# A change to a kernel

A Trainium2 kernel in raw Bass. Each change is traced through the code before it is run; then its result is given, and at the end why.

## The inputs

The reference program's inputs, by name, type and shape:

~~~text
x: float32 [16, 128, 128]
ctx_2048: float32 [16, 128, 256]
itok_Bx1_68_817: int32 [16, 1]
mask_BxS2_if0: int32 [16, 128]
mask_BxS2_fk1: float32 [16, 128]
g_xattn: float32 [4]
g_ffn: float32 [4]
L0_xattn_b: float32 [128]
L0_ffn_Wg: float32 [8, 128]
L0_ffn_bg: float32 [8]
L0_ffn_W1: float32 [8, 512, 128]
L0_ffn_b1: float32 [8, 512]
L0_ffn_W3: float32 [8, 512, 128]
L0_ffn_b3: float32 [8, 512]
L0_ffn_W2: float32 [8, 128, 512]
L0_ffn_b2: float32 [8, 128]
L1_xattn_W_in: float32 [128, 128]
L1_xattn_b_in: float32 [128]
L1_xattn_g_res: float32 [128]
L1_xattn_g_init: float32 [256]
L1_ffn_w1_w: float32 [512, 128]
L1_ffn_w1_s: float32 [512]
L1_ffn_w2_w: float32 [512, 128]
L1_ffn_w2_s: float32 [512]
L1_ffn_h1_w: float32 [512, 512]
L1_ffn_h1_s: float32 [512]
L1_ffn_h2_w: float32 [512, 512]
L1_ffn_h2_s: float32 [512]
L1_ffn_w3_w: float32 [128, 512]
L1_ffn_w3_s: float32 [128]
L2_xattn_W_src: float32 [256, 256]
L2_xattn_b_src: float32 [256]
L2_xattn_W_tgt: float32 [128, 128]
L2_xattn_b_tgt: float32 [128]
L2_xattn_W_out: float32 [128, 256]
L2_xattn_b_out: float32 [128]
L2_ffn_Wg: float32 [128, 8]
L2_ffn_bg: float32 [8]
L2_ffn_W1: float32 [8, 128, 512]
L2_ffn_b1: float32 [8, 512]
L2_ffn_W2: float32 [8, 512, 128]
L2_ffn_b2: float32 [8, 128]
L2_ffn_gamma: float32 [128]
L2_ffn_beta: float32 [128]
L3_xattn_w_qkv: float32 [384, 128]
L3_xattn_w_proj: float32 [128, 128]
L3_xattn_b_proj: float32 [128]
L3_ffn_router_w: float32 [128, 8]
L3_ffn_router_b: float32 [8]
L3_ffn_we_gate: float32 [8, 128, 128]
L3_ffn_we_up: float32 [8, 128, 128]
L3_ffn_we_down: float32 [8, 128, 128]
~~~

## The kernel

This version passes the check below. Parts that the changes do not touch are left out, as marked.

~~~python
from contextlib import ExitStack
import numpy as np
import concourse.bass as bass
from concourse import mybir
F32 = mybir.dt.float32
F32R = mybir.dt.float32r
I32 = mybir.dt.int32
U32 = mybir.dt.uint32
ALU = mybir.AluOpType
ACT = mybir.ActivationFunctionType
AX = mybir.AxisListType
NBAT = 16
# ... lines 13 to 23 left out
CP_COLS = [("ident", 128), ("tri", 128), ("dec", 128), ("iota", 128), ("ones", 128), ("iop", 1),
           ("kx", 1), ("qx", 1), ("before", 128), ("ecol", 128), ("first", 8), ("i128", 1), ("i32", 1)]
def places(cols):
    at, out = 0, {}
    for name, n in cols:
        out[name] = (at, at + n)
        at += n
    return out, at
WSP, WSN = places(WS_COLS)
VCP, VCN = places(VC_COLS)
BRP, BRN = places(BR_COLS)
CPP, CPN = places(CP_COLS)
# ... lines 36 to 69 left out
class Kernel:
    def __init__(self, nc, ctx, A, out):
# ... lines 72 to 76 left out
        self.SA, self.SB = (ctx.enter_context(nc.psum_tensor(f"banks{i}", [128, 1024], F32)) for i in range(2))
        self.PS = [t[:, 512 * i:512 * i + 512] for t in (self.SA, self.SB) for i in range(2)] + \
                  [ctx.enter_context(nc.psum_tensor(f"bank{i}", [128, 512], F32)) for i in range(4, 8)]
# ... lines 80 to 86 left out
        self.VC = sb(ctx, "VC", [128, VCN])
        self.BR = sb(ctx, "BR", [128, BRN])
        self.CP = sb(ctx, "CP", [128, CPN])
        self.RAW = sb(ctx, "RAW", [128, 2, RAWN])
        self.TG = sb(ctx, "TG", [128, 8])
        self.MK = sb(ctx, "MK", [128, NBAT])
        self.W = sb(ctx, "WGT", [128, 2, 16])
        self.PI = sb(ctx, "PI", [128, 2, 16], U32)
        self.Y = sb(ctx, "Y", [128, 3, 128])
        self.ST = sb(ctx, "ST", [128, 9, 32])
        self.RS = sb(ctx, "RS", [128, 9, 8])
        self.HALF = sb(ctx, "HALF", [128, 8])
        self.EXPB = sb(ctx, "EXPB", [128, 16])
        self.GB = sb(ctx, "GB", [128, 2, 128])
        self.ident = self.cp("ident")
        self.raw_in = [self.sig("raw0_loaded"), self.sig("raw1_loaded")]
        self.raw_freed = {}
    def sb(self, stack, name, shape, dt=F32):
        return stack.enter_context(self.nc.sbuf_tensor(name, shape, dt))
    def features(self, stack, tag):
        self.XTh, self.XTl = (self.sb(stack, f"XT{n}{tag}", [128, 2048], F32R) for n in "hl")
    def cp(self, n):
        return self.CP[:, CPP[n][0]:CPP[n][1]]
    def vc(self, n, i=0, k=1):
        a = VCP[n][0]
        return self.VC[:, a + i:a + i + k]
    def br(self, n):
        return self.BR[:, BRP[n][0]:BRP[n][1]]
    def ws(self, hi, n, a=0, b=None):
        s, e = WSP[n]
        return (self.WSh if hi else self.WSl)[:, s + a:(s + b if b is not None else e)]
    def wt(self, n, a=0, b=None):
        s, e = WSP[n]
        return self.WS[:, s + a:(s + b if b is not None else e)]
    def end_phase(self, counts):
        nc = self.nc
        self.phases += 1
        for e in (nc.tensor, nc.scalar, nc.vector, nc.gpsimd):
            e.drain().then_inc(self.phase_end.sem, 1)
        for e in (nc.tensor, nc.scalar, nc.vector, nc.gpsimd, nc.sync):
            e.wait_ge(self.phase_end.sem, 4 * self.phases)
        for name, n in counts.items():
            self.sig.done(name, n)
    def three(self, pe, out, ah, al, bh, bl, start=True, stop=True):
# ... lines 131 to 136 stand in the diff
        return i
    def sp_raw(self, i, src, n):
        sp = self.nc.sync
        if i >= 2:
            sp.wait_ge(*self.raw_freed[i - 2])
        sp.dma_start(self.RAW[:, i % 2, 0:n], src).then_inc(self.raw_in[i % 2].sem, 16)
    def raw(self, i):
        return self.RAW[:, i % 2, :]
    def raw_ready(self, i):
        return self.raw_in[i % 2](16 * (i // 2 + 1))
    def setup(self):
        nc, A, sig = self.nc, self.A, self.sig
        sp, act, dve, pool, pe = nc.sync, nc.scalar, nc.vector, nc.gpsimd, nc.tensor
        dv = self.dv
        self.SQ = SQ = self.sb(self.ctx, "SQ", [128, 4, NBAT])
        LI = self.sb(self.ctx, "LI", [128, NBAT], I32)
        CTX, X, BR, VC = self.CTX, self.X, self.BR, self.VC
        sp.dma_start(X[:, 0:4, :], A["x"][:, 0:4, :]).then_inc(sig("x0").sem, 16)
        sp.dma_start(self.CP[:, :], A["cpack"]).then_inc(sig("cp").sem, 16)
        act.dma_start(LI[:, :], A["lens"]).then_inc(sig("lens").sem, 16)
        act.dma_start(CTX[:, 0:4, :], A["ctx"][:, 0:4, :]).then_inc(sig("ctx0").sem, 16)
        act.dma_start(BR[:, :], A["brow"].to_broadcast([128, BRN])).then_inc(sig("br").sem, 16)
        pool.memset(self.HALF[:, :], -0.5)
        pool.memset(self.EXPB[:, :], float(np.exp(np.float64(1.0)))).then_inc(sig("consts").sem, 1)
        dve.wait_ge(*sig("lens")(16))
        dve.tensor_copy(SQ[:, 1, :], LI[:, :]).then_inc(sig("lens_f").sem, 1)
        pe.wait_ge(*sig("cp")(16))
        pe.wait_ge(*sig("lens_f")(1))
        pe.matmul(self.PS[7][:, 0:16], self.cp("tri"), SQ[:, 1, :], start=True, stop=True).then_inc(sig("ends").sem, 1)
    def dve_stats(self, slot, aps):
        dve, st = self.nc.vector, self.ST[:, slot, :]
        for i, ap in enumerate(aps):
            dve.bn_stats(st[:, 8 + 6 * i:14 + 6 * i], ap).then_inc(*self.dv.up())
        for i in range(len(aps)):
            dve.wait_ge(self.dv.sem, self.dv.n - len(aps) + 1 + i)
            ins = dve.bn_aggr(st[:, 2 * i:2 * i + 2], st[:, 8 + 6 * i:14 + 6 * i])
        ins.then_inc(self.sig("stats").sem, 1)
    def pool_rsqrt(self, n, slot, k, rms=False, over=1.0):
        pool, rs = self.nc.gpsimd, self.RS[:, slot, :]
        mul, add = (1.0 + LN_EPS, LN_EPS * LN_EPS) if rms else (over, over * LN_EPS)
        mv = self.ST[:, slot, 0:2 * k].rearrange("p (b c) -> p b c", c=2)
        pool.wait_ge(*self.sig("stats")(n))
        pool.tensor_scalar(rs[:, 0:k], mv[:, :, 1], mul, add, ALU.mult, ALU.add).then_inc(*self.po.up())
        pool.wait_ge(*self.po.now())
        pool.tensor_tensor(rs[:, 0:k], rs[:, 0:k], self.HALF[:, 0:k], ALU.pow).then_inc(self.sig("rsqrt").sem, 1)
    def dve_normal(self, n, slot, i, dst, src):
        dve = self.nc.vector
        dve.wait_ge(*self.sig("rsqrt")(n))
        return dve.tensor_scalar(dst, src, self.ST[:, slot, 2 * i:2 * i + 1], self.RS[:, slot, i:i + 1],
                                 ALU.subtract, ALU.mult)
    def pool_normal(self, n, slot, over, dst, src):
        pool, po, rs, mv = self.nc.gpsimd, self.po, self.RS[:, slot, :], self.ST[:, slot, 0:2]
        pool.wait_ge(*self.sig("stats")(n))
        pool.tensor_scalar(rs[:, 1:2], mv[:, 0:1], -1.0, 1.0, ALU.mult, ALU.mult).then_inc(*po.up())
        pool.tensor_scalar(rs[:, 0:1], mv[:, 1:2], over, over * LN_EPS, ALU.mult, ALU.add).then_inc(*po.up())
        pool.wait_ge(*po.now())
        pool.tensor_tensor(rs[:, 0:1], rs[:, 0:1], self.HALF[:, 0:1], ALU.pow).then_inc(*po.up())
# ... lines 194 to 199 stand in the diff
        self.NH = 128 // HD
        self.NG = self.NH // 4
        self.W = 128 * self.NG
        self.P = self.NH * NB // 8
        self.WO = 32 * self.NH
        sb = K.sb
        self.QT = sb(st, f"QT{tag}", [128, 4, self.W])
        self.NM = sb(st, f"NM{tag}", [128, 4, self.NH])
        self.NMT = sb(st, f"NMT{tag}", [self.NH, 2, 128])
        self.EE = sb(st, f"EE{tag}", [128, 2, 2 * self.P, 512])
        self.VV = sb(st, f"VV{tag}", [128, NV, self.WO])
        self.OT = sb(st, f"OT{tag}", [128, 2, self.WO + extra])
        self.ON = sb(st, f"ON{tag}", [128, 2, 160])
    def rows(self, ap):
        return ap.rearrange("p (h r) -> p h r", r=32)
    def constant_rows(self, eng, dst, n, col):
        one = self.K.cp("ones").unsqueeze(1).to_broadcast([128, n, 128])
        return eng.tensor_scalar(dst.rearrange("p (n k) -> p n k", k=128), one, col, 1.0, ALU.mult, ALU.mult)
    def init(self, eng, col):
        K = self.K
        eng.wait_ge(*K.sig("cp")(16))
        self.constant_rows(eng, self.QT[:, :, :].rearrange("p i w -> p (i w)"), 4 * self.NG, col).then_inc(K.sig("qc").sem, 1)
    def init_values(self):
        pool, K, HD, po = self.K.nc.gpsimd, self.K, self.HD, self.K.po
        pool.memset(self.VV[:, :, :], 0.0).then_inc(*po.up())
        pool.wait_ge(*po.now())
        v = self.VV[:, :, :].rearrange("p i (h r) -> p (i h) r", r=32)
        pool.memset(v[:, :, HD:HD + 1], 1.0).then_inc(K.sig("sums_made").sem, 1)
        pool.wait_ge(*K.sig("sums_made")(1))
    def act_values(self):
        act, K, HD, n = self.K.nc.scalar, self.K, self.HD, self.NV * self.WO // 128
        ones = K.cp("ones")
        act.activation(self.VV[:, :, :].rearrange("p i (n r) -> p (i n) r", r=128), ones.unsqueeze(1).to_broadcast([128, n, 128]),
                       ACT.Copy, scale=0.0).then_inc(*K.ac.up())
        act.wait_ge(*K.ac.now())
        v = self.VV[:, :, :].rearrange("p i (h r) -> p (i h) r", r=32)
        act.copy(v[:, :, HD:HD + 1], ones[:, 0:4 * n].unsqueeze(2)).then_inc(K.sig("sums_made").sem, 1)
    def counts(self):
        n, f = NBAT, NBAT * self.P
        return {"qc": 1, "sums_made": 1, "s1": f, "m1": f, "nm_turned": n, "nmt": n, "s2": f, "ee": f, "pv": n, "ot": n, "o_turned": n,
                "on": n, "part": self.parted} | {f"q{i}": 16 * 4 for i in range(4)} | {f"qm{i}": 16 * 4 for i in range(4)}
    parted = 0
    def fills(self, n):
        return self.P * n
    def places(self, p, i):
        if self.NB == 2:
            return [(2 * (p // 2) + i, 2 * (p % 2) + m // 2, m % 2) for m in range(4)]
        if self.NG == 2:
            return [(2 * (m // 2) + i, m % 2, 0) for m in range(4)]
        return [(2 * p + i, m, 0) for m in range(4)]
# ... lines 250 to 261 left out
    def sp_queries(self, b, src):
        return self.sp_rows(self.QT[0:128:self.step, b % 4, :], src, self.K.sig(f"q{b % 4}").sem)
    def sp_largest(self, b):
        sp, sig = self.K.nc.sync, self.K.sig
        sp.wait_ge(*sig("nmt")(b + 1))
        row = self.QT[31:128:32, b % 4, :]
        sp.dma_start(row.rearrange("u (g q) -> u g q", g=self.NG), self.NMT[:, b % 2, :]).then_inc(sig(f"qm{b % 4}").sem, 16)
    def queries_in(self, b):
        return self.K.sig(f"q{b % 4}")(16 * (b // 4 + 1))
    def largest_in(self, b):
        return self.K.sig(f"qm{b % 4}")(16 * (b // 4 + 1))
    def pool_values(self, slot, src, mult):
        pool = self.K.nc.gpsimd
        return pool.tensor_scalar(self.rows(self.VV[:, slot, :])[:, :, 0:self.HD],
                                  src.rearrange("p (h d) -> p h d", d=self.HD), mult, 1.0, ALU.mult, ALU.mult)
    def turn(self, T, src, n):
        pe = self.K.nc.tensor
        for g in range(n):
            ins = pe.transpose(T[:, 128 * g:128 * g + 128], src[:, 128 * g:128 * g + 128], self.K.ident)
        return ins
    def pe_largest(self, b, T):
        pe, sig = self.K.nc.tensor, self.K.sig
        pe.wait_ge(*sig("m1")(self.fills(b + 1)))
        return pe.transpose(T[0:self.NH, :], self.NM[:, b % 4, :], self.K.ident)
    def pe_scores(self, p, b1, moving, b3, keys):
        pe, sig, K = self.K.nc.tensor, self.K.sig, self.K
        do1, do3 = 0 <= b1 < NBAT, 0 <= b3 < NBAT
        n1, n3 = self.fills(b1) + p, self.fills(b3) + p
        if do1:
            if p == 0:
                pe.wait_ge(*self.queries_in(b1))
                self.pe_keys_in(b1)
            if n1 >= 1:
                pe.wait_ge(*sig("m1")(n1))
        if do3:
            if p == 0:
                pe.wait_ge(*self.largest_in(b3))
            if n3 >= 1:
                pe.wait_ge(*sig("ee")(n3))
        wide = 128 * self.NB
        for m in range(4):
            if self.NG == 2 and m == 2 and (do1 or do3):
                ins.then_inc(sig("part").sem, 1)
# ... lines 305 to 310 stand in the diff
                    out = K.SA[:, 512 * i + 128 * m:512 * i + 128 * m + wide]
                    if self.NB == 2:
                        out = out.rearrange("p (a k) -> p a k", a=2)
                    ins = pe.matmul(out, self.QT[r, b1 % 4, 128 * g:128 * g + 128], moving(r, 128 * g), start=True, stop=True)
                if m + self.NB == 4:
                    ins.then_inc(sig("s1").sem, 1)
            if do3:
                for i in range(2):
                    u, g, kb = self.places(p, i)[m]
                    u = (u + 2) % 4
                    r = slice(32 * u, 32 * u + 32)
                    ins = pe.matmul(K.SB[:, 512 * i + 128 * m:512 * i + 128 * m + 128], keys(kb, r, 128 * g),
                                    self.QT[r, b3 % 4, 128 * g:128 * g + 128], start=True, stop=True)
                if m == 3:
                    ins.then_inc(sig("s2").sem, 1)
    def pe_values(self, b, slots, h0, h1):
        pe, sig, NB = self.K.nc.tensor, self.K.sig, self.NB
        pe.wait_ge(*sig("ee")(self.fills(b + 1)))
        for g in range(h0 // 4, h1 // 4):
            for kb in range(NB):
                for u in range(4):
                    h = 4 * g + u
                    ins = pe.matmul(self.K.PS[4][32 * u:32 * u + 32, 128 * g:128 * g + 128],
                                    self.VV[:, slots[kb], 32 * h:32 * h + 32], self.weights(b, h, kb), start=(kb == 0),
                                    stop=(kb == NB - 1))
        return ins
    def pe_out(self, b, T):
        pe, sig = self.K.nc.tensor, self.K.sig
        pe.wait_ge(*sig("ot")(b + 1))
        self.turn(T, self.OT[:, b % 2, 0:self.WO], self.NH // 4).then_inc(sig("o_turned").sem, 1)
    def act_largest(self, b, T):
        act, sig = self.K.nc.scalar, self.K.sig
        act.wait_ge(*sig("nm_turned")(b + 1))
        if b >= 2:
            act.wait_ge(*self.largest_in(b - 2))
        return act.copy(self.NMT[:, b % 2, :], T[0:self.NH, :])
    def act_exp(self, b, p):
        act, sig = self.K.nc.scalar, self.K.sig
        if p == 0 and b >= 2:
            act.wait_ge(*sig("pv")(b - 1))
        act.wait_ge(*sig("s2")(self.fills(b) + p + 1))
        act.activation(self.EE[:, b % 2, 2 * p:2 * p + 2, :].rearrange("p i k -> p (i k)"), self.K.SB[:, :],
                       ACT.Exp).then_inc(sig("ee").sem, 1)
    def act_gather(self, b):
        act, sig = self.K.nc.scalar, self.K.sig
        act.wait_ge(*sig("pv")(b + 1))
        if b >= 2:
            act.wait_ge(*sig("o_turned")(b - 1))
        act.copy(self.OT[:, b % 2, 0:self.WO], self.K.PS[4][:, 0:self.WO]).then_inc(sig("ot").sem, 1)
    def dve_max(self, b, p):
        dve, sig, src = self.K.nc.vector, self.K.sig, self.K.SA[:, :]
        nm = self.NM[:, b % 4, :]
        if p == 0 and b >= 4:
            dve.wait_ge(*sig("nm_turned")(b - 3))
        if self.NB == 2:
            out = nm.rearrange("p (u g) -> p u g", u=4)[:, 2 * (p // 2):2 * (p // 2) + 2, 2 * (p % 2):2 * (p % 2) + 2]
            src = src.rearrange("p (i g k) -> p i g k", i=2, g=2)
        elif self.NG == 2:
            out = nm.rearrange("p (a i g) -> p i a g", a=2, i=2)
            src = src.rearrange("p (i a g k) -> p i a g k", i=2, a=2, g=2)
        else:
            out, src = nm[:, 8 * p:8 * p + 8], src.rearrange("p (m k) -> p m k", m=8)
        dve.wait_ge(*sig("s1")(self.fills(b) + p + 1))
        dve.tensor_reduce(out, src, AX.X, ALU.max, negate=True).then_inc(sig("m1").sem, 1)
    def dve_out(self, b, T):
        dve, sig, dv, NH, HD = self.K.nc.vector, self.K.sig, self.K.dv, self.NH, self.HD
        o3 = self.rows(T[:, 0:self.WO])
        on = self.ON[:, b % 2, :]
        rc = on[:, 128:128 + NH].unsqueeze(2)
        dve.wait_ge(*sig("o_turned")(b + 1))
        dve.reciprocal(rc, o3[:, :, HD:HD + 1]).then_inc(*dv.up())
        dve.wait_ge(*dv.now())
        dve.tensor_tensor(on[:, 0:128].rearrange("p (h d) -> p h d", d=HD), o3[:, :, 0:HD],
                          rc.to_broadcast([128, NH, HD]), ALU.mult).then_inc(sig("on").sem, 1)
    def pe_keys_in(self, b):
        raise NotImplementedError
class Heads0(Heads):
    def pe_keys_in(self, b):
        pe, sig = self.K.nc.tensor, self.K.sig
        pe.wait_ge(*sig(f"keys_in{b // 4}")(16))
        if b == 0:
            pe.wait_ge(*sig("key_masks")(16 * 4))
        if b % 4 == 0 and b >= 4:
            pe.wait_ge(*sig("key_masks")(16 * (b + 4)))
class Heads2(Heads):
    def pe_keys_in(self, b):
        pe, sig = self.K.nc.tensor, self.K.sig
        pe.wait_ge(*sig(f"keys_in{b % 4}")(16 * (b // 4 + 1)))
# ... lines 399 to 404 stand in the diff
        if b % 4 == 0:
            pe.wait_ge(*sig(f"context_in{b // 4}")(16))
class Attn0:
    LAST = NBAT + 3
    def __init__(self, K, st, early):
        self.K, self.early = K, early
        self.BMT = K.sb(st, "BMT0", [16, 2, 128])
        self.IT = K.sb(st, "IT0", [16, 1], I32)
        self.ITF = K.sb(st, "ITF0", [16, 1])
        self.B0 = K.sb(st, "B00", [16, 128])
        self.XN = K.sb(st, "XN0", [128, 2, 128])
        self.QC = K.sb(st, "QC0", [128, 2, 128])
        self.EQ, self.SC = (K.sb(st, n, [128, 512]) for n in ("EQ", "SC"))
        self.CB = self.UU = self.EQ
        self.MT = self.SC
        self.H = Heads0(K, st, "0", 8, 1, 4)
        self.KT = K.sb(st, "KT0", [128, 8, 512])
        self.keys_constant(K.nc.vector, 0)
    def keys_constant(self, eng, g):
        K = self.K
        if g < 2:
            eng.wait_ge(*K.sig("cp")(16))
        self.H.constant_rows(eng, self.KT[:, 4 * g:4 * g + 4, :].rearrange("p b k -> p (b k)"), 16, K.cp("kx")).then_inc(K.sig(f"kx{g}").sem, 1)
    def counts(self):
        n = NBAT
        return self.H.counts() | {"stats": n, "xn1": n, "x_turned": n, "qcc": n, "vv": n, "x_done": n,
                                  "key_masks": 16 * 16} | {f"kx{i}": 1 for i in range(2)} | \
            {"bm": 1, "itok": 16, "b0": 16} | {f"{n}{i}": 16 for n in ("x", "ctx") for i in range(1, 4)} | \
            {f"dep{n}": 4 for n in ("", "_eq", "_count", "_cb", "_sc", "_mix", "_mt", "_uu", "_sum", "_ms", "_rs")} | {f"keys_in{i}": 16 for i in range(4)}
    @staticmethod
    def stage(s):
        return (s - 1) // 3, (s - 1) % 3
    def sp_keys(self, g):
        K, sig, sp = self.K, self.K.sig, self.K.nc.sync
        if g < 2:
            sp.wait_ge(*sig(f"kx{g}")(1))
        else:
            sp.wait_ge(*sig("s2")(self.H.fills(4 * g - 4)))
        c = 4 * g % 8
        sp.dma_start(self.KT[0:128:4, c:c + 4, :], K.A["keys"][:, 4 * g:4 * g + 4, :]).then_inc(sig(f"keys_in{g}").sem, 16)
    def sp_masks(self, b0, b1):
        K, sig, sp = self.K, self.K.sig, self.K.nc.sync
        for u in range(4):
# ... lines 448 to 451 left out
        K, H, sig, sp = self.K, self.H, self.K.sig, self.K.nc.sync
# ... lines 453 to 488 left out
    def pe(self):
        K, H, sig, pe = self.K, self.H, self.K.sig, self.K.nc.tensor
        A, B, C = (K.PS[i][:, :] for i in (5, 6, 7))
        read_a, read_b, read_c = [], [], [sig("bidx")(1)]
        for s in range(0, self.LAST + 1):
            b1, b2, b3, b4 = s - 1, s - 2, s - 3, s - 4
            keys = lambda kb, r, c: self.KT[r, b3 % 8, c:c + 128]
            moving = lambda r, c: self.KT[r, b1 % 8, c:c + 128]
            H.pe_scores(0, b1, moving, b3, keys)
            if s < NBAT:
# ... lines 499 to 501 left out
                pe.transpose(A[:, 0:128], self.XN[:, s % 2, :], K.ident).then_inc(sig("x_turned").sem, 1)
# ... lines 503 to 513 left out
            H.pe_scores(1, b1, moving, b3, keys)
# ... lines 515 to 520 left out
            if 0 <= g < NGRP:
# ... lines 522 to 531 left out
                else:
                    pe.wait_ge(*sig("dep_mt")(g + 1))
                    pe.wait_ge(*sig("dep_uu")(g + 1))
                    for i in range(4):
                        c = slice(128 * i, 128 * i + 128)
# ... lines 537 to 541 left out
        K, H, sig, act = self.K, self.H, self.K.sig, self.K.nc.scalar
# ... lines 543 to 569 left out
        K, sig, dve, dv = self.K, self.K.sig, self.K.nc.vector, self.K.dv
# ... lines 571 to 579 left out
        K, H, sig, dve, dv = self.K, self.H, self.K.sig, self.K.nc.vector, self.K.dv
# ... lines 581 to 621 left out
        K, sig, dve, dv, SQ = self.K, self.K.sig, self.K.nc.vector, self.K.dv, self.K.SQ
# ... lines 623 to 629 left out
        K, sig, pool, po = self.K, self.K.sig, self.K.nc.gpsimd, self.K.po
# ... lines 631 to 646 left out
    def dve_depool_start(self, g):
        K, sig, dve, dv = self.K, self.K.sig, self.K.nc.vector, self.K.dv
        st, rs = K.ST[:, 4, :], K.RS[:, 4, :]
        cols = [(4 * g + i, slice(128 * i, 128 * i + 128)) for i in range(4)]
# ... lines 651 to 662 left out
        K, sig, dve, dv = self.K, self.K.sig, self.K.nc.vector, self.K.dv
# ... lines 664 to 677 left out
        K, sig, dve = self.K, self.K.sig, self.K.nc.vector
# ... lines 679 to 685 left out
    def dve_depool(self, g, part):
        K, sig, dve, dv = self.K, self.K.sig, self.K.nc.vector, self.K.dv
        rs = K.RS[:, 4, :]
        cols = [(4 * g + i, slice(128 * i, 128 * i + 128)) for i in range(4)]
# ... lines 690 to 709 left out
        K, sig, pool = self.K, self.K.sig, self.K.nc.gpsimd
# ... lines 711 to 716 left out
        K, H, sig, pool = self.K, self.H, self.K.sig, self.K.nc.gpsimd
# ... lines 718 to 740 left out
class Features:
    def __init__(self, K, XB, banks):
        self.K, self.XB, self.banks = K, XB, banks
    def dve_normal(self, g, n, slot):
        K = self.K
# ... lines 746 to 749 left out
        K, pe = self.K, self.K.nc.tensor
# ... lines 751 to 753 left out
        K, act = self.K, self.K.nc.scalar
        act.wait_ge(*K.sig("xn_turned")(n))
        act.copy(K.XTh[:, 512 * g:512 * g + 512], T).then_inc(K.sig("xt_hi").sem, 1)
    def dve_lo(self, n, g, T):
        K, dve, c = self.K, self.K.nc.vector, slice(512 * g, 512 * g + 512)
        dve.wait_ge(*K.sig("xt_hi")(n))
        dve.tensor_tensor(K.XTl[:, c], T, K.XTh[:, c].bitcast(F32), ALU.subtract).then_inc(K.sig("xt_lo").sem, 1)
class Early:
    def __init__(self, K, st, tag, raw0, src, WN, parts, behind, bank):
        self.K, self.raw0, self.src, self.WN, self.parts = K, raw0, src, WN, parts
# ... lines 764 to 766 left out
        self.T = K.PS[bank][:, :]
        self.stats_at = {4 * g + 3 + behind: g for g in range(3)}
        self.turn_at = {16: 0, 17: 1, 14 + behind: 2}
    def part(self, k):
        return slice(k * self.WN // self.parts, (k + 1) * self.WN // self.parts)
# ... lines 772 to 775 left out
        K, dve, dv, st = self.K, self.K.nc.vector, self.K.dv, self.K.ST[:, 5 + g, :]
# ... lines 777 to 783 left out
        K, pool, po = self.K, self.K.nc.gpsimd, self.K.po
# ... lines 785 to 793 left out
        K, act = self.K, self.K.nc.scalar
# ... lines 795 to 800 left out
        K, pe = self.K, self.K.nc.tensor
# ... lines 802 to 804 left out
        K, act = self.K, self.K.nc.scalar
        act.wait_ge(*K.sig("xn_turned")(g + 1))
        act.copy(K.XTh[:, 512 * g:512 * g + 512], T).then_inc(K.sig("xt_hi").sem, 1)
    def dve_lo(self, g, T):
        K, dve, c = self.K, self.K.nc.vector, slice(512 * g, 512 * g + 512)
# ... lines 810 to 823 left out
        K, dve = self.K, self.K.nc.vector
# ... lines 825 to 837 left out
        K, pool = self.K, self.K.nc.gpsimd
# ... lines 839 to 845 left out
class Router:
    TILES = 23
    def __init__(self, K, st, tag, raw0, wname, bname, gate, tgcol, behind, bank, chunks):
        self.K, self.tag, self.raw0, self.gate, self.tgcol, self.behind = K, tag, raw0, gate, tgcol, behind
        self.wname, self.bname, self.chunks = wname, bname, chunks
        self.T = K.PS[bank][:, :]
# ... lines 852 to 886 left out
    def act_hi(self, c):
        K, act = self.K, self.K.nc.scalar
        hi, _, src = self.chunk(c)
# ... lines 890 to 893 left out
        K = self.K
# ... lines 895 to 898 left out
        K, sp, sig = self.K, self.K.nc.sync, self.K.sig
# ... lines 900 to 906 left out
        K, sp, sig = self.K, self.K.nc.sync, self.K.sig
# ... lines 908 to 931 left out
        K, pe, sig = self.K, self.K.nc.tensor, self.K.sig
# ... lines 933 to 938 left out
        K, pe, sig = self.K, self.K.nc.tensor, self.K.sig
# ... lines 940 to 950 left out
        K, pe, sig = self.K, self.K.nc.tensor, self.K.sig
# ... lines 952 to 961 left out
        K, pe, sig, n = self.K, self.K.nc.tensor, self.K.sig, 2 * h + j + 1
# ... lines 963 to 973 left out
        K, pe, sig, T, sel = self.K, self.K.nc.tensor, self.K.sig, self.T, self.SEL[0:64, h, 0:self.TILES]
# ... lines 975 to 992 left out
        K, act, sig = self.K, self.K.nc.scalar, self.K.sig
# ... lines 994 to 1002 left out
        K, act, sig = self.K, self.K.nc.scalar, self.K.sig
# ... lines 1004 to 1013 left out
        K, sig, dve = self.K, self.K.sig, self.K.nc.vector
# ... lines 1015 to 1034 left out
    def dve_second(self, h):
        sig, dve, op, rm, b = self.K.sig, self.K.nc.vector, self.dve_small, self.RM, slice(8 * h, 8 * h + 8)
# ... lines 1037 to 1045 left out
                          ALU.add).then_inc(sig("sums").sem, 1)
    def dve_weights(self, h):
        K, sig, dve, op = self.K, self.K.sig, self.K.nc.vector, self.dve_small
        rm, b = self.RM, slice(8 * h, 8 * h + 8)
# ... lines 1050 to 1059 left out
    def dve_places(self, h):
        K, sig, dve, op = self.K, self.K.sig, self.K.nc.vector, self.dve_small
        b = slice(8 * h, 8 * h + 8)
# ... lines 1063 to 1077 left out
        K, sig, dve, n = self.K, self.K.sig, self.K.nc.vector, 2 * h + j
# ... lines 1079 to 1084 left out
            ins.then_inc(sig("columns").sem, 1)
    def dve_list(self, h, j):
        K, sig, dve, n = self.K, self.K.sig, self.K.nc.vector, 2 * h + j + 1
# ... lines 1088 to 1099 left out
        K, sig, dve, T, n = self.K, self.K.sig, self.K.nc.vector, self.T, self.TILES
# ... lines 1101 to 1106 left out
        K, dve, sig, dv = self.K, self.K.nc.vector, self.K.sig, self.K.dv
# ... lines 1108 to 1138 left out
        K, pool, sig = self.K, self.K.nc.gpsimd, self.K.sig
# ... lines 1140 to 1146 left out
        K, pool, po, sig = self.K, self.K.nc.gpsimd, self.K.po, self.K.sig
# ... lines 1148 to 1167 left out
        K, pool, sig = self.K, self.K.nc.gpsimd, self.K.sig
# ... lines 1169 to 1171 left out
        K, pool, sig, n = self.K, self.K.nc.gpsimd, self.K.sig, 2 * h + j
# ... lines 1173 to 1185 left out
        K = self.K
# ... lines 1187 to 1197 left out
        K = self.K
# ... lines 1199 to 1208 left out
class Experts:
    def __init__(self, K, st, early, tag, wname, bname, gate, chunks, NW, NC):
        self.K, self.early_part, self.tag, self.raw0, self.src, self.WN = K, early, tag, early.raw0, early.src, early.WN
# ... lines 1212 to 1239 left out
        K, sp, sig = self.K, self.K.nc.sync, self.K.sig
# ... lines 1241 to 1266 left out
        K = self.K
# ... lines 1268 to 1274 left out
        K, dve = self.K, self.K.nc.vector
# ... lines 1276 to 1280 left out
    def pe_logits(self, g, T):
        K, pe = self.K, self.K.nc.tensor
# ... lines 1283 to 1285 left out
        c = slice(512 * g, 512 * g + 512)
        K.three(pe, T[0:32, :], K.ws(1, self.wname), K.ws(0, self.wname), K.XTh[:, c], K.XTl[:, c]).then_inc(K.sig("logits").sem, 1)
    def act_logits(self, g, T):
        K, act = self.K, self.K.nc.scalar
# ... lines 1290 to 1292 left out
        K, pe = self.K, self.K.nc.tensor
# ... lines 1294 to 1298 left out
        K, sig, dve, dv = self.K, self.K.sig, self.K.nc.vector, self.K.dv
# ... lines 1300 to 1353 left out
        K, pool = self.K, self.K.nc.gpsimd
        pool.wait_ge(*K.sig("w_diff")(1))
        pool.tensor_tensor(self.RM[:, 4, :], K.EXPB[:, :], self.RM[:, 3, :], ALU.pow).then_inc(K.sig("w_pow").sem, 1)
    def pe_weights(self, T):
        K, pe = self.K, self.K.nc.tensor
        pe.wait_ge(*K.sig("cw")(1))
        pe.transpose(T[:, 0:128], self.O1[:, :], K.ident).then_inc(K.sig("c_turned").sem, 1)
    def act_weights(self, T):
        K, act = self.K, self.K.nc.scalar
# ... lines 1363 to 1371 left out
        K, sig, dve = self.K, self.K.sig, self.K.nc.vector
# ... lines 1373 to 1377 left out
class Routed:
    HALF = Router.TILES
    NT = 2 * Router.TILES
    def __init__(self, K, st, router, bank, target):
        self.K, self.R, tag = K, router, router.tag
        sb = K.sb
        router.T = K.PS[bank][:, :]
# ... lines 1385 to 1392 left out
        self.sums = Sums(K, self.BRAW[:, 0:1024].rearrange("p (b j d) -> p b j d", b=4, j=2), 0, 8, target)
        K.ys = self.ys = [K.nc.dram_tensor(f"ys{tag}{h}", (self.HALF * 128, 128), F32, kind="Internal").ap() for h in range(2)]
# ... lines 1395 to 1407 left out
        K, sp, sig, R = self.K, self.K.nc.sync, self.K.sig, self.R
# ... lines 1409 to 1431 left out
    def dve_positions(self, h):
        K, dve, sig, R, op = self.K, self.K.nc.vector, self.K.sig, self.R, self.R.dve_small
        tb, b = self.TB[:, h, :], slice(8 * h, 8 * h + 8)
# ... lines 1435 to 1442 left out
        K, dve, sig = self.K, self.K.nc.vector, self.K.sig
# ... lines 1444 to 1448 left out
        K, pool, sig = self.K, self.K.nc.gpsimd, self.K.sig
# ... lines 1450 to 1473 left out
        self.K.results = [self.stored(t) for t in range(self.NT - 3, self.NT)]
# ... lines 1475 to 1484 left out
    def pe_turn(self, t):
        K, pe, sig = self.K, self.K.nc.tensor, self.K.sig
# ... lines 1487 to 1489 left out
        pe.transpose(K.PS[7][:, 0:128], self.XG[:, t % 4, :], K.ident).then_inc(sig("xt_done").sem, 1)
    def act_hi(self, t):
        K, act, sig = self.K, self.K.nc.scalar, self.K.sig
# ... lines 1493 to 1497 left out
        K, dve, sig = self.K, self.K.nc.vector, self.K.sig
# ... lines 1499 to 1501 left out
        K, pe, sig = self.K, self.K.nc.tensor, self.K.sig
# ... lines 1503 to 1508 left out
    def pe_product(self, t, v, bank, a, n, bias):
        pe = self.K.nc.tensor
        xh, xl, one = self.XH[:, t % 2, :], self.XL[:, t % 2, :], self.ONE[:, t % 4, :]
        wh, wl = self.of(self.R.WH, v, a, a + n), self.of(self.R.WL, v, a, a + n)
        pe.matmul(bank, xh, wh, start=True, stop=False)
        pe.matmul(bank, xh, wl, start=False, stop=False)
        pe.matmul(bank, xl, wh, start=False, stop=False)
        return pe.matmul(bank, one, self.BI[:, bias:bias + n], start=False, stop=True)
    def pe(self):
        K, pe, sig = self.K, self.K.nc.tensor, self.K.sig
# ... lines 1519 to 1572 left out
        K, act, sig = self.K, self.K.nc.scalar, self.K.sig
# ... lines 1574 to 1635 left out
        K, dve, sig = self.K, self.K.nc.vector, self.K.sig
# ... lines 1637 to 1642 left out
class Routed0(Routed):
    NB = 1152
# ... lines 1645 to 1658 left out
        K = self.K
# ... lines 1660 to 1699 left out
        K, sig = self.K, self.K.sig
# ... lines 1701 to 1704 left out
    def second_weights(self, c):
        a = slice(512 * (c % 2), 512 * (c % 2) + 512)
# ... lines 1707 to 1709 left out
    def act_more(self, a, b):
        K, act, sig = self.K, self.K.nc.scalar, self.K.sig
        for c in range(a, b):
            hi, _, src = self.second_weights(c)
# ... lines 1714 to 1719 left out
        K, pool, sig = self.K, self.K.nc.gpsimd, self.K.sig
# ... lines 1721 to 1725 left out
        K, dve, sig = self.K, self.K.nc.vector, self.K.sig
# ... lines 1727 to 1731 left out
        K, pe, sig = self.K, self.K.nc.tensor, self.K.sig
# ... lines 1733 to 1739 left out
        K, act, sig = self.K, self.K.nc.scalar, self.K.sig
# ... lines 1741 to 1747 left out
        K, dve, sig = self.K, self.K.nc.vector, self.K.sig
# ... lines 1749 to 1754 left out
        K, pe, sig = self.K, self.K.nc.tensor, self.K.sig
# ... lines 1756 to 1778 left out
class Routed2(Routed):
    NB = 640
# ... lines 1781 to 1817 left out
    def pe_second(self, t, v):
# ... lines 1819 to 1823 left out
        for k in range(4):
            w = self.R.W2[:, bass.DynSlice(v, 1), k, :].rearrange("p o d -> p (o d)")
            c = slice(128 * k, 128 * k + 128)
# ... lines 1827 to 1830 left out
class Experts3(Experts):
# ... lines 1832 to 1871 left out
    def pe(self):
        K, sig, pe = self.K, self.K.sig, self.K.nc.tensor
        N = len(self.seq)
        for i in range(N + 3):
            if i < N:
                e, g, k = self.seq[i]
                c = slice(512 * g, 512 * g + 512)
# ... lines 1879 to 2002 left out
class Lead:
# ... lines 2004 to 2056 left out
    def pe_win(self):
        K, pe = self.K, self.K.nc.tensor
        pe.wait_ge(*K.sig("l_lo")(1))
        for i in range(4):
            c = slice(128 * i, 128 * i + 128)
# ... lines 2062 to 2072 left out
class Mlp:
# ... lines 2074 to 2110 left out
    def bank(self, u):
# ... lines 2112 to 2120 left out
    def pe_win(self, g):
# ... lines 2122 to 2125 left out
        for i in range(4):
            c = slice(512 * g + 128 * i, 512 * g + 128 * i + 128)
# ... lines 2128 to 2140 left out
    def pe_mlp(self, g):
        K, sig, pe = self.K, self.K.sig, self.K.nc.tensor
        c = slice(512 * g, 512 * g + 512)
# ... lines 2144 to 2147 left out
        for r in range(8):
# ... lines 2149 to 2152 left out
            K.three(pe, self.bank(u), *self.pe_w1(a, 128), xh, xl).then_inc(sig("m_h").sem, 1)
            if r == 1 and g >= 1:
                self.pe_last_turn(g - 1)
        for layer, base in ((0, 1024), (1, 3072)):
            order = [(o, i) for o in range(2) for i in range(3)] + [(0, 3), (1, 3)] + \
                    [(o, i) for o in range(2, 4) for i in range(4)]
            for q, (o, i) in enumerate(order):
# ... lines 2160 to 2164 left out
                ins = K.three(pe, self.bank(u), *self.pe_w1(base + 512 * i + 128 * o, 128), hh[:, i, 0, :], hh[:, i, 1, :],
# ... lines 2166 to 2191 left out
    def act(self):
        K, sig, act, F = self.K, self.K.sig, self.K.nc.scalar, self.F
        self.act_w1(0, 4)
        for g in range(NGRP):
            for a in range(13):
# ... lines 2197 to 2200 left out
                if a < 4:
                    act.wait_ge(*sig("m_h")(16 * g + 2 * a + 1))
                    ins = act.activation(s, self.bank(16 * g + 2 * a), ACT.Silu, scale=K.vc("w1s", a))
                elif a < 12:
                    o = (a - 4) % 4
                    act.wait_ge(*sig("m_h")(16 * g + 8 + a - 4 + 1))
                    ins = act.activation(s, self.bank(16 * g + 8 + a - 4), ACT.Gelu, scale=K.vc("h1s" if a < 8 else "h2s", o))
# ... lines 2208 to 2217 left out
    def dve_w1(self, n0, n1):
        K, sig, dve = self.K, self.K.sig, self.K.nc.vector
        for n in range(n0, n1):
            k, m = n // 2, 352 * (n % 2)
            w = slice(352 * n, 352 * n + 352)
# ... lines 2223 to 2245 left out
    def dve(self):
        K, sig, dve, F = self.K, self.K.sig, self.K.nc.vector, self.F
        self.dve_w1(0, 4)
        for g in range(NGRP):
            f = g + 1
            for k in range(4):
# ... lines 2252 to 2254 left out
                dve.scalar_tensor_tensor(out=self.P[:, n % 2, :], in0=self.bank(16 * g + 2 * k + 1), scalar=K.vc("w2s", k),
# ... lines 2256 to 2325 left out
class Attn2(Projected):
# ... lines 2327 to 2375 left out
    def pe(self):
# ... lines 2377 to 2382 left out
        for s in range(0, self.LAST + 1):
            b1, b3, b4, b5 = (s - i for i in (1, 3, 4, 5))
            keys = lambda kb, r, c: self.KT[r, b3 % NBAT, c:c + 128]
            moving = lambda r, c: self.KT[r, b1 % NBAT, c:c + 128]
# ... lines 2387 to 2395 left out
            H.pe_scores(0, b1, moving, b3, keys)
            if 0 <= b4:
                for r in read_o:
                    pe.wait_ge(*r)
                if 0 <= b5:
                    pe.wait_ge(*sig("on")(b5 + 1))
                    ins = pe.transpose(O[:, 256:384], H.ON[:, b5 % 2, 0:128], K.ident)
# ... lines 2403 to 2437 left out
    def pe_turns(self, s):
# ... lines 2439 to 2441 left out
        for i in range(2):
            pe.transpose(A[:, 128 * i:128 * i + 128], K.CTX[:, s, 128 * i:128 * i + 128], K.ident)
        pe.wait_ge(*sig("xn1")(s + 1))
        pe.transpose(A[:, 256:384], self.XN[:, s % 2, :], K.ident).then_inc(sig("x_turned").sem, 1)
    def act(self):
# ... lines 2447 to 2449 left out
        for s in range(0, self.LAST + 1):
            b1, b3, b4, b5 = (s - i for i in (1, 3, 4, 5))
            if 0 <= b4:
                c = slice(0 if b4 < NBAT else 256, 384 if 0 <= b5 else 256)
# ... lines 2454 to 2532 left out
class Attn3(Projected):
# ... lines 2534 to 2567 left out
        r = K.DEP[:, b, :]
        dve.wait_ge(*sig("e_rsqrt")(b + 1))
        dve.scalar_tensor_tensor(out=r, in0=r, scalar=K.ST[:, slot, 0:1], in1=K.GB[:, 0, :], op0=ALU.subtract,
                                 op1=ALU.mult).then_inc(*dv.up())
        dve.wait_ge(*dv.now())
        dve.scalar_tensor_tensor(out=K.X[:, b, :], in0=r, scalar=K.RS[:, slot, 0:1], in1=K.X[:, b, :], op0=ALU.mult,
                                 op1=ALU.add).then_inc(*dv.up())
        dve.wait_ge(*dv.now())
        K.dve_stats(b % 4, [K.X[:, b, :]])
    def keys_constant(self, eng, g):
        K = self.K
        self.H.constant_rows(eng, self.KT[:, 4 * g:4 * g + 4, :].rearrange("p b k -> p (b k)"), 16, K.cp("kx")).then_inc(K.sig(f"kx{g}").sem, 1)
    def sp_keys(self, g):
        K, sig, sp = self.K, self.K.sig, self.K.nc.sync
        sp.wait_ge(*sig(f"kx{g}")(1))
        sp.dma_start(self.KT[0:128:4, 4 * g:4 * g + 4, :], K.A["keys"][:, 4 * g:4 * g + 4, :]).then_inc(sig(f"context_in{g}").sem, 16)
    def counts(self):
        n = NBAT
        return self.H.counts() | self.sums.counts() | {"e_stats": n, "e_rsqrt": n, "scaled_q": 1, "stats": n, "vv": n, "vself": n, "xn1": n, "x_biased": n, "x_turned": n,
                                  "u_turned": n, "ft": n, "ut": n, "kq": n, "kqc": n, "proj": n, "outp": n,
                                  "x_done": n} | {f"keys_in{i}": 16 * 4 for i in range(4)} | {f"kx{i}": 1 for i in range(5)} | {f"context_in{i}": 16 for i in range(4)}
    def sp(self):
        K, H, sig, sp = self.K, self.H, self.K.sig, self.K.nc.sync
        self.sp_keys(0)
        for s in range(0, self.LAST + 1):
            b2 = s - 2
            if s == 4:
                self.early.sp()
            if 1 <= s < 4:
                self.sp_keys(s)
            if s < NBAT:
                sp.wait_ge(*sig("kqc")(s + 1))
                if s == 0:
                    sp.wait_ge(*sig("kx4")(1))
                if s >= 4:
                    sp.wait_ge(*sig("s2")(H.fills(s - 3)))
                elif s == 0:
                    sp.wait_ge(*sig("qc")(1))
                H.sp_rows(self.KT[0:128:4, NBAT + s % 4, :], self.KQ[:, s % 2, 128:256], sig(f"keys_in{s % 4}").sem)
                H.sp_queries(s, self.KQ[:, s % 2, 0:128])
            if 0 <= b2 < NBAT:
                H.sp_largest(b2)
    def pe(self):
# ... lines 2611 to 2616 stand in the diff
            moving = lambda r, c: self.KT[r, b1 % NBAT:own1 + 1:own1 - b1 % NBAT, c:c + 128]
            keys = lambda kb, r, c: self.KT[r, own3 if kb else b3 % NBAT, c:c + 128]
            slots = [b4 % 4, 4 + b4 % 4]
            def scores(j):
                H.pe_scores(j, b1, moving, b3, keys)
            def values(h):
                if 0 <= b4 < NBAT:
                    if h == 0:
                        pe.wait_ge(*sig("vv")(b4 + 1))
                        pe.wait_ge(*sig("vself")(b4 + 1))
                        if b4 >= 1:
                            pe.wait_ge(*sig("ot")(b4))
                    ins = H.pe_values(b4, slots, h, h + 4)
                    if h == 12:
                        ins.then_inc(sig("pv").sem, 1)
            if s < NBAT:
                for r in read_a:
                    pe.wait_ge(*r)
# ... lines 2635 to 2641 stand in the diff
            if 0 <= b2 < NBAT:
                H.pe_largest(b2, C[:, 0:128]).then_inc(sig("nm_turned").sem, 1)
                read_c.append(sig("nmt")(b2 + 1))
            if 0 <= b5:
                pe.wait_ge(*sig("on")(b5 + 1))
                pe.transpose(C[:, 128:256], H.ON[:, b5 % 2, 0:128], K.ident).then_inc(sig("u_turned").sem, 1)
                read_c.append(sig("ut")(b5 + 1))
# ... lines 2649 to 2654 stand in the diff
                for r in read_b:
                    pe.wait_ge(*r)
                for g in range(2):
                    ins = pe.matmul(B[:, 128 * g:128 * g + 128], K.wt("Wqkv", 128 * g, 128 * g + 128), f, start=True, stop=True)
                ins.then_inc(sig("kq").sem, 1)
# ... lines 2660 to 2665 stand in the diff
                read_a = [sig("vself")(s + 1)]
            if 0 <= b5:
                for r in read_c:
                    pe.wait_ge(*r)
                read_c = []
                pe.matmul(C[:, 256:384], self.UT[:, b5 % 2, :], K.wt("Wproj"), start=True, stop=True).then_inc(sig("outp").sem, 1)
                read_c.append(sig("x_done")(b5 + 1))
            self.early.pe(s, read_a)
            scores(3)
            if 0 <= b4 < NBAT:
                for r in read_b:
                    pe.wait_ge(*r)
                H.pe_out(b4, B)
                read_b = [sig("on")(b4 + 1)]
    def act(self):
        K, H, sig, act = self.K, self.H, self.K.sig, self.K.nc.scalar
        A, B, C = (K.PS[i][:, :] for i in (5, 6, 7))
        H.act_values()
        for s in range(0, self.LAST + 1):
            b2, b3, b4, b5 = (s - i for i in range(2, 6))
            def exps(*js):
                if 0 <= b3 < NBAT:
                    for j in js:
                        H.act_exp(b3, j)
            if s < NBAT:
                act.wait_ge(*sig("x_turned")(s + 1))
                if s >= 2:
                    act.wait_ge(*sig("proj")(s - 1))
                act.copy(self.FT[:, s % 2, :], A[:, 0:128]).then_inc(sig("ft").sem, 1)
            exps(0)
            if 0 <= b5:
                act.wait_ge(*sig("u_turned")(b5 + 1))
            if 0 <= b2 < NBAT:
                H.act_largest(b2, C[:, 0:128]).then_inc(sig("nmt").sem, 1)
            if 0 <= b5:
                if b5 >= 2:
                    act.wait_ge(*sig("outp")(b5 - 1))
                act.copy(self.UT[:, b5 % 2, :], C[:, 128:256]).then_inc(sig("ut").sem, 1)
            exps(1)
            if s < NBAT:
                act.wait_ge(*sig("kq")(s + 1))
                if s >= 2:
                    act.wait_ge(*sig(f"keys_in{(s - 2) % 4}")(16 * ((s - 2) // 4 + 1)))
# ... lines 2709 to 2715 left out
    def dve(self):
# ... lines 2717 to 2720 left out
        H.constant_rows(dve, H.QT[:, :, :].rearrange("p i w -> p (i w)"), 16, 0.0).then_inc(sig("qc").sem, 1)
# ... lines 2722 to 2835 left out
def constants():
# ... lines 2837 to 2843 left out
    cols = {"ident": np.eye(128, dtype=f), "tri": (i[:, None] <= i[None, :]).astype(f), "dec": dec,
# ... lines 2845 to 2851 left out
    cpack = np.concatenate([cols[n] for n, _ in CP_COLS], axis=1)
    return np.ascontiguousarray(cpack)
def kernel(**inputs):
# ... lines 2855 to 2861 left out
    def wide(w):
# ... lines 2863 to 2867 left out
    ws = {
        "Wg0": wide(a["L0_ffn_Wg"].T), "Wg2": wide(a["L2_ffn_Wg"]), "Wr3": wide(a["L3_ffn_router_w"]), "Win": a["L1_xattn_W_in"].T,
# ... lines 2870 to 2897 left out
    arrays = {
# ... lines 2899 to 2901 left out
        "wsmall": cat([ws[n] for n, _ in WS_COLS], axis=1), "vcols": cat([vcs[n] for n, _ in VC_COLS], axis=1),
        "brow": cat([brs[n] for n, _ in BR_COLS])[None, :],
# ... lines 2904 to 2921 left out
~~~

## The check

Each version is built for the chip and then run in the instruction-level simulator with its race detector on. The run must end, and the outputs must be finite and agree with the reference within bounds. A version can fail by a data race, a semaphore race, a deadlock, NaN or inf, wrong values, a read of memory that it has not written, or a refusal by the build. The simulator fills memory that was never written with NaN and refuses most reads of bytes that still belong to an earlier tile.

## Change 1, to the kernel above

~~~diff
--- before.py
+++ after.py
@@ -131,6 +131,9 @@
         pe.matmul(out, ah, bh, start=start, stop=False)
         pe.matmul(out, ah, bl, start=False, stop=False)
         return pe.matmul(out, al, bh, start=False, stop=stop)
+    def unused(self, bank, n):
+        for _ in range(n):
+            self.nc.tensor.transpose(self.PS[bank][:, 0:128], self.ident, self.ident)
     def turn4(self, pe, T, src):
         for G in range(4):
             i = pe.transpose(T[:, 128 * G:128 * G + 128], src[:, 128 * G:128 * G + 128], self.ident)
@@ -194,6 +197,7 @@
         pool.wait_ge(*po.now())
         return pool.tensor_scalar(dst, src, rs[:, 1:2], rs[:, 0:1], ALU.add, ALU.mult)
 class Heads:
+    beside = False
     def __init__(self, K, st, tag, HD, NB, NV, extra=0):
         self.K, self.HD, self.NB, self.NV = K, HD, NB, NV
         self.step = 32 // HD
@@ -305,6 +309,12 @@
                 self.parted += 1
                 pe.wait_ge(*sig("part")(self.parted))
             if do1 and m % self.NB == 0:
+                for i in range(2 if self.beside and not do3 else 0):
+                    u, g, _ = self.places(p, i)[m]
+                    u = (u + 2) % 4
+                    r = slice(32 * u, 32 * u + 31)
+                    pe.matmul(K.SB[:, 512 * i + 128 * m:512 * i + 128 * m + wide].rearrange("p (a k) -> p a k", a=2),
+                              self.QT[r, b1 % 4, 128 * g:128 * g + 128], moving(r, 128 * g), start=True, stop=True)
                 for i in range(2):
                     u, g, _ = self.places(p, i)[m]
                     r = slice(32 * u, 32 * u + 31)
@@ -399,6 +409,7 @@
         if b == 0:
             pe.wait_ge(*sig("key_masks")(16 * 4))
 class Heads3(Heads):
+    beside = True
     def pe_keys_in(self, b):
         pe, sig = self.K.nc.tensor, self.K.sig
         pe.wait_ge(*sig(f"keys_in{b % 4}")(16 * (b // 4 + 1)))
@@ -2611,6 +2622,8 @@
         K, H, sig, pe = self.K, self.H, self.K.sig, self.K.nc.tensor
         A, B, C = (K.PS[i][:, :] for i in (5, 6, 7))
         read_a, read_b, read_c = [], [sig("scaled_q")(1)], []
+        unused = lambda n: K.unused(4, n)
+        unused(80)
         for s in range(0, self.LAST + 1):
             b1, b2, b3, b4, b5 = (s - i for i in range(1, 6))
             own1, own3 = NBAT + b1 % 4, NBAT + b3 % 4
@@ -2635,7 +2648,11 @@
                 pe.wait_ge(*sig("xn1")(s + 1))
                 pe.transpose(A[:, 0:128], self.XN[:, s % 2, :], K.ident).then_inc(sig("x_turned").sem, 1)
                 read_a = [sig("ft")(s + 1)]
+            if s < 3:
+                unused(8)
             scores(0)
+            if 0 < s < 4:
+                unused(4)
             for r in read_c:
                 pe.wait_ge(*r)
             read_c = []
@@ -2649,6 +2666,8 @@
             values(0)
             values(4)
             scores(1)
+            if 0 < s < 3:
+                unused(4)
             if s < NBAT:
                 f = self.FT[:, s % 2, :]
                 pe.wait_ge(*sig("ft")(s + 1))
@@ -2660,6 +2679,8 @@
                 read_b = [sig("kqc")(s + 1)]
             values(8)
             scores(2)
+            if 0 < s < 4:
+                unused(4)
             values(12)
             if s < NBAT:
                 pe.matmul(A[:, 128:256], f, K.wt("Wqkv", 256, 384), start=True, stop=True).then_inc(sig("proj").sem, 1)
~~~

### Trace

1. The diff, hunk by hunk.
 - `Kernel.unused` adds `n` transposes of `ident` into `PS[bank][:, 0:128]`, with no increment.
 - `Heads.beside = False` is a class flag, which `Heads3` sets to True.
 - `pe_scores` gains two matmuls per even `m` when `self.beside and not do3`. They write `K.SB`, read `QT` and `KT`, and have no increment.
 - `Attn3.pe` gains `unused(80)` before the loop, `unused(8)` for s in 0..2, and `unused(4)` after `scores(0)` (s 1..3), after `scores(1)` (s 1..2) and after `scores(2)` (s 1..3). All go to bank 4.
 - No semaphore, count or tensor is added.

2. Operands of `unused`. `self.PS[4]` is the first of the separate `[128, 512]` F32 psum tensors, so `[:, 0:128]` is 512 bytes inside one 2 KiB bank. Input and identity are `self.ident`, which is `CP[:, 0:128]` in F32. `CP` is written by the setup DMA, and PE executed `pe.wait_ge(*sig("cp")(16))` in `setup`. PE is the writer and PSUM is its only legal target. The form equals `pe.transpose(A[:, 0:128], ..., K.ident)`. Legal.

3. Who else touches bank 4 during `Attn3`? The printed users are `pe_values` (writer) and `act_gather` (reader). `values(h)` is guarded by `if 0 <= b4 < NBAT`, with b4 = s - 4, so its first write is at s = 4. The last `unused` is at s = 3 after `scores(2)`. ACT reads bank 4 after `sig("pv")(b + 1)`, and pv first rises at s = 4 from the matmul at `h == 12`, later on the same PE queue. The Trainium skill's TensorE page states that MATMULs start and complete in program order, so every spare transpose has landed by then. No reader overlaps.

4. Do the spare transposes disturb accumulation in bank 4? They set or clear written-bits on columns 0:128. `pe_values` begins each (h, g) with `start=(kb == 0)`, and kb = 1 accumulates onto the same columns and quadrant. Each u owns a quadrant. Within one quadrant the groups g run one after another: start, stop, then the next g. No spare transpose falls between kb = 0 and kb = 1, since none exists from s = 4 on. The stale identity is overwritten.

5. Row tiles in bank 4: the transposes contract 128 rows, and `VV[:, slots[kb], ...]` also has 128 partitions. Both use the full row span, so two different row tiles never share this bank.

6. Could an earlier phase still be reading bank 4 when `unused(80)` starts, since it has no wait? `end_phase` drains PE, ACT, DVE and Pool, and every engine waits `4 * self.phases`. The call before `Attn3` is in left-out lines, though `Attn3.counts` has the form that `end_phase` consumes. Nothing printed shows an access to bank 4 surviving into this phase; a small residue of doubt stays.

7. Shape facts for `beside`. `values(12)` and `H.pe_values(b4, slots, h, h + 4)` imply 16 heads; `slots` has two entries and `scores(3)` exists. So HD = 8, NH = 16, NG = 4, NB = 2, P = 16*2//8 = 4, `wide` = 256 and m takes 0 and 2. `K.SB[:, 512*i + 128*m : + 256]`: m = 0 gives 0:256 and m = 2 gives 256:512, plus 512 for i = 1. Each stays inside one bank. Rearranged to `[128, 2, 128]` it matches `moving`. For b1 = 0, `KT[r, 0:17:16, c:c+128]` selects slots 0 and 16; for b1 = 1, `1:18:16` selects 1 and 17. Row slices are 32u to 32u+31, starting at 0/32/64/96 as in the main path. Legal.

8. When does it run? `do1` needs 0 <= s-1 < 16 and `not do3` needs s < 3 or s >= 19. Together that is s = 1 and s = 2 only. At the end, s = 19 has b1 = 18, so do1 is false.

9. Are the bytes it reads written? At p = 0 the main path reads u = 0, 1, but the new matmuls read u = 2, 3, two sub-steps earlier than before. `queries_in(b1)` waits for q0 at 16, and the DMA behind it targets `self.QT[0:128:self.step, b % 4, :]` with step 4, hence rows in all four groups. The constant rows come from `constant_rows(... QT ...)` with `qc`; SP waits `sig("qc")(1)` at s == 0 before that DMA, so q0 carries the order. For `KT`, `pe_keys_in` waits `keys_in{b % 4}` and, at b = 0, `context_in0`; both DMAs cover `0:128:4`, and they were preceded by waits on `kx4` and `kx0`. At b = 1 the context slot 1 lies in group 0, already loaded. There is no unwritten read.

10. Can a later write overtake these reads? `sp_largest(0)` writes `QT[31:128:32, 0, :]`, rows 31, 63, 95 and 127. The new slice `32*u` to `32*u + 31` stops before row 31 of the group. At s = 2 the reads are of slot 1 anyway. The query DMA for s = 4 reuses slot 0 after `sig("s2")(H.fills(1))`, that is s2 >= 4, raised by PE at s = 3 after all the new matmuls. The write of `KT` slot 16 sits behind the same wait. Ordered.

11. Do different row tiles meet in one SB bank? The PSUM page warns that two unordered TensorE writes from different row tiles of one tiling mode into one bank and quadrant collide. With `u = (2*(p // 2) + i + 2) % 4`, bank PS[2] (i = 0) gets tile 2 at p = 0, 1 and tile 0 at p = 2, 3. PS[3] gets tile 3, then tile 1. The change happens from p = 1 to p = 2. At s = 1, p = 2, n1 = 2 and PE waits m1(2). DVE raises it after s1(2), which rides on the last main matmul of p = 1, issued after that p's SB matmuls. Completion is in program order, so tile 2 is finished before tile 0 starts. From s = 1, p = 3 (tile 0) to s = 2, p = 0 (tile 2), the wait is m1(4), with the same result.

12. Is the handover to the real SB use safe? At s = 3, p = 0, do3 is true with b3 = 0, and n3 = 0 gives no `ee` wait. The previous SB writes were tile 0 and 1 at s = 2, p = 3; the new ones use `u = (u + 2) % 4` = 2 and 3. However, do1 is also true there: b1 = 2, n1 = 8, so PE waits m1(8), which needs s1(8), raised behind the last spare SB matmuls. Closed by `pe.wait_ge(*sig("m1")(n1))`.

13. Main against spare matmuls inside one p: tiles 0/1 go to SA and 2/3 to SB, or the reverse, always separate banks. Does DVE read SB? `dve_max` reads only SA. ACT reads SB only in `act_exp`, after s2(1), which comes at s = 3. The four `m` writes there use `start=True` and cover all 512 columns of each bank, so no spare value survives.

14. `ins` still comes from the main loop before `ins.then_inc(sig("s1").sem, 1)`; the new calls do not rebind it. `u` and `r` are rebound in the main loop before use. The `part` branch needs NG == 2, so it is not taken.

15. Weighing: every new write goes to a bank with no reader at that time, and each reused bank has a wait on a later completion. The riskiest new access is the spare SB write whose row tile changes; it is closed by the `m1` wait, both within `beside` and at s = 3. The remaining doubt is the unseen phase boundary before `unused(80)`. The forecast is that the version passes.

Verdict before the run: it passes the check (chance of passing: 89 in 100).

### Result

The version passed the check. It also gave the right result on a Trainium2 chip.

## Why change 1 passed

A near version failed with a data race:

~~~text
PsumBankConflict: PSUM bank conflict (core 0): PE WRITE(banks1) and the earlier PE WRITE(banks1) both use PSUM bank 2, partitions 0-31, and nothing orders them: the earlier instruction is PE instruction #4077 and engine PE is only synchronized with PE instructions through #4076. PSUM collision: two Tensor Engine matmuls from different row tiles (stationary operands at SBUF partitions 64 and 0, tiling mode 32x128) write the same PSUM bank quadrant (partitions 0-127 and 0-127) without ordering. The PE array runs different row tiles of one tiling mode concurrently; on trn2 this is NRT error 1004 (PSUM_COLLISION) at 4 or more fp32 columns per matmul and silently wrong sums at 1-2 columns.
[cut]
~~~

From that version to this one:

~~~diff
--- before.py
+++ after.py
@@ -310,4 +310,10 @@
                 pe.wait_ge(*sig("part")(self.parted))
             if do1 and m % self.NB == 0:
+                for i in range(2 if self.beside and not do3 else 0):
+                    u, g, _ = self.places(p, i)[m]
+                    u = (u + 2) % 4
+                    r = slice(32 * u, 32 * u + 31)
+                    pe.matmul(K.SB[:, 512 * i + 128 * m:512 * i + 128 * m + wide].rearrange("p (a k) -> p a k", a=2),
+                              self.QT[r, b1 % 4, 128 * g:128 * g + 128], moving(r, 128 * g), start=True, stop=True)
                 for i in range(2):
                     u, g, _ = self.places(p, i)[m]
@@ -319,11 +325,4 @@
                 if m + self.NB == 4:
                     ins.then_inc(sig("s1").sem, 1)
-                if self.beside and not do3:
-                    for i in range(2):
-                        u, g, _ = self.places(p, i)[m]
-                        u = (u + 2) % 4
-                        r = slice(32 * u, 32 * u + 31)
-                        pe.matmul(K.SB[:, 512 * i + 128 * m:512 * i + 128 * m + wide].rearrange("p (a k) -> p a k", a=2),
-                                  self.QT[r, b1 % 4, 128 * g:128 * g + 128], moving(r, 128 * g), start=True, stop=True)
             if do3:
                 for i in range(2):
~~~

The tightest place is `K.SB` in the fill where its row tile changes. With `u = (u + 2) % 4`, bank 2 (i = 0) takes stationary rows from 64 for p = 0, 1 and from 0 for p = 2, 3. Before each fill except the very first (n1 = 0), PE executes `pe.wait_ge(*sig("m1")(n1))`. `dve_max` raises `m1` only after `s1`, and `ins.then_inc(sig("s1").sem, 1)` sits on the last main matmul at m = 2. The spare matmuls stand before that matmul. As the TensorE page states, matmuls complete in program order, so the wait covers them.

The near version issued the ones of m = 2 after the increment. Its wait then reached only the matmul that carries `s1`. The message fits: PE is synchronized "through #4076", and the unordered write is #4077, likely the i = 0 spare at m = 2, directly behind the `s1` carrier. Partitions 64 and 0 fit a tile change such as p = 1 to p = 2; the message does not name s or p. The rule, that different row tiles of one tiling mode may not write one bank and quadrant unordered, is in the PSUM page and in the message, and they agree. No chip result is shown for the near version.

The trace in hindsight. The forecast was right. Step 11 decided it: it found the row-tile change in bank 2 and closed it through `m1` and the place of the `s1` increment, and that place is exactly what the near version lacked. Step 12 closed the same hazard at s = 3, where n1 = 8. One statement is too narrow: step 4 confines the written-bits that the spare transposes clear to columns 0:128, while the PSUM page has a clear by a first matmul reach the whole 2 KiB bank in the quadrants written. Its conclusion stands, because no spare transpose runs once `pe_values` has begun and each of its groups opens with `start=(kb == 0)`. Recounted: P = 4, spare matmuls only at s = 1 and s = 2, m1(2) at s = 1 with p = 2, m1(4) at s = 2 with p = 0. Step 6 rested on a left-out call of `end_phase`, and step 13's claim that only `act_exp` reads `K.SB` rested partly on left-out ACT lines. The pass found no conflict at either place in the simulator, and the chip result was right.

To carry over. When extra matmuls write a PSUM bank whose row tile changes between fills, check that they are issued before the matmul whose increment the next fill's wait depends on, not merely that a wait exists.
